# A change to a kernel

A Trainium2 kernel in raw Bass for eight cores. Each change is traced through the code before it is run; then its result is given, and at the end why.

## The inputs

From the reference program:

~~~python
kernel_name = 'mk_seq_postln_d1_jaxref_1024_7c282a'
def setup_inputs(seed: int = 0):
    np.random.seed(seed)
    _w = jnp.asarray
    def _L0_attn_setup():
        import jax, jax.numpy as jnp
        import numpy as np
        DIM = 1024
        NUM_HEADS = 16
        NUM_KV_HEADS = 2
        HEAD_DIM = DIM // NUM_HEADS
        REPEATS = NUM_HEADS // NUM_KV_HEADS
        WINDOW = 256
        HALF = WINDOW // 2
        BATCH, SEQ = (2, 2048)
        key = jax.random.key(seed)
        ks = jax.random.split(key, 9)
        sc = 1.0 / np.sqrt(DIM)
        return {'x': jax.random.normal(ks[0], (BATCH, SEQ, DIM), jnp.float32), 'Wq': jax.random.normal(ks[1], (DIM, NUM_HEADS * HEAD_DIM), jnp.float32) * sc, 'bq': jax.random.normal(ks[2], (NUM_HEADS * HEAD_DIM,), jnp.float32) * 0.01, 'Wk': jax.random.normal(ks[3], (DIM, NUM_KV_HEADS * HEAD_DIM), jnp.float32) * sc, 'bk': jax.random.normal(ks[4], (NUM_KV_HEADS * HEAD_DIM,), jnp.float32) * 0.01, 'Wv': jax.random.normal(ks[5], (DIM, NUM_KV_HEADS * HEAD_DIM), jnp.float32) * sc, 'bv': jax.random.normal(ks[6], (NUM_KV_HEADS * HEAD_DIM,), jnp.float32) * 0.01, 'Wo': jax.random.normal(ks[7], (DIM, DIM), jnp.float32) * sc, 'bo': jax.random.normal(ks[8], (DIM,), jnp.float32) * 0.01}
    _L0_attn_in = _L0_attn_setup()
    def _L0_ffn_setup():
        import jax, jax.numpy as jnp
        import numpy as np
        OUT_FEATURES = 512
        IN_FEATURES = 512
        def _unfold_tt(G1, G2):
            W = jnp.einsum('abcd,cefg->abefdg', G1, G2)
            return W.reshape(OUT_FEATURES, IN_FEATURES)
        key = jax.random.key(seed)
        ks = jax.random.split(key, 5)
        std = np.sqrt(2.0 / IN_FEATURES).astype(np.float32)
        x = jax.random.normal(ks[0], (8, 4096, 2 * IN_FEATURES), dtype=jnp.float32)
        G1_R = jax.random.uniform(ks[1], (1, 32, 4, 32), jnp.float32, -std, std)
        G2_R = jax.random.uniform(ks[2], (4, 16, 1, 16), jnp.float32, -std, std)
        G1_I = jax.random.uniform(ks[3], (1, 32, 4, 32), jnp.float32, -std, std)
        G2_I = jax.random.uniform(ks[4], (4, 16, 1, 16), jnp.float32, -std, std)
        bias_real = jnp.zeros((OUT_FEATURES,), jnp.float32)
        bias_imag = jnp.zeros((OUT_FEATURES,), jnp.float32)
        return {'x': x, 'G1_R': G1_R, 'G2_R': G2_R, 'G1_I': G1_I, 'G2_I': G2_I, 'bias_real': bias_real, 'bias_imag': bias_imag}
    _L0_ffn_in = _L0_ffn_setup()
    _d = {
        "L0_attn_x": _L0_attn_in["x"],
        "L0_attn_Wq": _L0_attn_in["Wq"],
        "L0_attn_bq": _L0_attn_in["bq"],
        "L0_attn_Wk": _L0_attn_in["Wk"],
        "L0_attn_bk": _L0_attn_in["bk"],
        "L0_attn_Wv": _L0_attn_in["Wv"],
        "L0_attn_bv": _L0_attn_in["bv"],
        "L0_attn_Wo": _L0_attn_in["Wo"],
        "L0_attn_bo": _L0_attn_in["bo"],
        "L0_ffn_G1_R": _L0_ffn_in["G1_R"],
        "L0_ffn_G2_R": _L0_ffn_in["G2_R"],
        "L0_ffn_G1_I": _L0_ffn_in["G1_I"],
        "L0_ffn_G2_I": _L0_ffn_in["G2_I"],
        "L0_ffn_bias_real": _L0_ffn_in["bias_real"],
        "L0_ffn_bias_imag": _L0_ffn_in["bias_imag"],
    }
    _x0 = _d["L0_attn_x"]
    _d["L0_attn_x"] = jax.random.normal(jax.random.fold_in(jax.random.key(seed), 1), (16, 2048, 1024), dtype=_x0.dtype)
    del _x0
    return _d
~~~

## The kernel

This version passes the check below. Parts that the changes do not touch are left out, as marked.

~~~python
import numpy as np
import ml_dtypes
import concourse.bass as bass
import concourse.mybir as mybir
from concourse.ap import AP
from concourse.bass_utils import run_bass_kernel_spmd
F32 = mybir.dt.float32
BF16 = mybir.dt.bfloat16
AF = mybir.ActivationFunctionType
ALU = mybir.AluOpType
D = 1024
NT = 32
SEQT = 16
NG = 8
Q_END = NT - 4
K3 = Q_END - 4
XW = 1536
EPS = 1e-5
SHIFT = -32.0
KTW = 18 * 128
VBW = 18 * 130
BLOCKS = [0, 2, 1]
EXPOS = {0: 0, 2: 2048, 1: 4096}
# ... lines 24 to 33 left out
def build_nc():
    nc = bass.Bass("TRN2", target_bir_lowering=False)
    def dram_in(name, shape, dt=F32):
        return nc.dram_tensor(name, shape, dt, kind="ExternalInput").ap()
    x_d = dram_in("x", [NT * 128, D])
    xt_d = dram_in("xt", [NT * 128, D])
    wq_d = dram_in("wq", [128, 8 * D])
    bq_d = dram_in("bq", [128, 8])
    wk_d = dram_in("wk", [128, D])
    bk_d = dram_in("bk", [128, 1])
    wv_d = dram_in("wv", [128, D])
    bv_d = dram_in("bv", [128])
    wo_d = dram_in("wo", [128, 8 * D])
    bo_d = dram_in("bo", [D])
    g_d = dram_in("g", [128, 576])
    beta_d = dram_in("beta", [D])
    mask_d = dram_in("mask", [128, 256], BF16)
    dmask_d = dram_in("dmask", [128, 512], BF16)
    ident_d = dram_in("ident", [128, 128], BF16)
    y_d = nc.dram_tensor("y", [NT * 128, D], F32, kind="ExternalOutput").ap()
    def sb(name, cols, dt):
        return nc.alloc_sbuf_tensor(name, [128, cols], dt).ap()
    wq_sb = sb("wq_sb", 8192, BF16)
    wo_sb = sb("wo_sb", 8192, BF16)
    wk_sb = sb("wk_sb", 1024, BF16)
    wv_sb = sb("wv_sb", 1024, BF16)
# ... lines 60 to 62 left out
    wd = sb("wd", 2048, BF16)
    wsn = sb("wsn", 2048, BF16)
    XT = sb("XT", 2 * 4096, BF16)
    QT = sb("QT", 2 * 4096, BF16)
    KT = sb("KT", 2 * KTW, BF16)
    VB = sb("VB", 2 * VBW, BF16)
    EX = sb("EX", 2 * 6144, BF16)
    attn = sb("attn", 2 * D, BF16)
    attnT = sb("attnT", 2 * D, BF16)
    xr = sb("xr", 4 * D, F32)
    x1 = sb("x1", 2 * D, BF16)
    x1T = sb("x1T", 2 * XW, BF16)
    xb = sb("xb", 4 * D, F32)
# ... lines 76 to 86 left out
    nm2 = sb("nm2", 4, F32)
    nb1 = sb("nb1", 4, F32)
    nb2 = sb("nb2", 4, F32)
    bq_sb = sb("bq_sb", 8, F32)
    bk_sb = sb("bk_sb", 1, F32)
    bv_b = sb("bv_b", 128, F32)
    bo_b = sb("bo_b", D, F32)
    beta_b = sb("beta_b", D, F32)
    shift = sb("shift", 1, F32)
    eps = sb("eps", 1, F32)
    mask = sb("mask_s", 256, BF16)
    dmask = sb("dmask_s", 512, BF16)
    ident = sb("ident_s", 128, BF16)
    gb = sb("gb", 576, BF16)
    gexp = xb.bitcast(BF16)
    pS = nc.alloc_psum_tensor("pS", [128, 2048], F32).ap()
    pW = nc.alloc_psum_tensor("pW", [128, 2048], F32).ap()
    def ap(base, offset, dims):
        return AP(base.tensor, offset, dims)
    def sem(name):
        return nc.alloc_semaphore(name)
    d_dmask = sem("d_dmask")
    d_const = sem("d_const")
    d_ident = sem("d_ident")
    d_mask = sem("d_mask")
    d_bo = sem("d_bo")
    d_beta = sem("d_beta")
    d_gates = sem("d_gates")
    d_wk = sem("d_wk")
    d_x0 = [sem(f"d_x0_{i}") for i in range(2)]
    act_h = sem("act_h")
    d_wv = sem("d_wv")
    d_wq = [sem(f"d_wq{i}") for i in range(8)]
    d_wo = [sem("d_wo0"), sem("d_wo1")]
    d_xr = [sem(f"d_xr{i}") for i in range(4)]
    d_y = [sem(f"d_y{i}") for i in range(4)]
    d_xt = [sem(f"d_xt{i}") for i in range(8)]
    d_at = [sem(f"d_at{i}") for i in range(2)]
    d_x1t = [sem(f"d_x1t{i}") for i in range(2)]
    pe_w = sem("pe_w")
    pe_s = sem("pe_s")
    pe_a = sem("pe_a")
    act_w = sem("act_w")
# ... lines 130 to 138 left out
    dve_w = sem("dve_w")
# ... lines 140 to 148 left out
    gp_i = sem("gp_i")
    gp_r = sem("gp_r")
    gp_b = sem("gp_b")
    gp_x1 = sem("gp_x1")
    head = [("K", 0), ("V", 0), ("Q", 0), ("Q", 1), ("Q", 2)] + [("G", n) for n in range(4, 8)] + [("Q", n) for n in range(3, 8)]
    wlist = [(u, (n % 4,)) for n, u in enumerate(head)]
    for i in range(NT):
        g, j = i // 4, i % 4
        p, o, r = i - 1, i - 2, i - 4
        S = [(("S", 3 * i + k), (4, 5, 6, 7)) for k in range(3)]
        A = [(("A", 2 * p + k), (2, 3)) for k in range(2)] if p >= 0 else []
        Q = [(("Q", n), (b,)) for n, b in q_chunks(i)]
        V = [(("V", (g + 1) * 4 + j), (2,))]
        K = [(("K", g + 1), (3,))] if j == 0 else []
        if r < 0:
            O = [(("O", 2 * o + k), (k,)) for k in range(2)] if o >= 0 else []
            if i == 0:
                G = [(("G", n), ((n + 2) % 4,)) for n in range(4)]
                wlist += G[:2] + S[:1] + Q[:1] + S[1:2] + Q[1:] + V + S[2:] + K + G[2:]
            elif i == 1:
                wlist += S[:1] + A[:1] + Q[:1] + S[1:2] + A[1:] + Q[1:2] + S[2:] + Q[2:] + V
            elif i == 2:
# ... lines 171 to 173 left out
        elif i < Q_END:
            F = [(("F", 2 * r), (2,)), (("F", 2 * r + 1), (3,)), (("H", r), (1,))]
            O = [(("O", 2 * o + k), (k,)) for k in range(2)]
            wlist += S[:1] + A[:1] + Q[:1] + A[1:] + Q[1:] + S[1:2] + F + S[2:] + O[:1] + V + K + O[1:]
        else:
            F = [(("F", 2 * r + k), (k,)) for k in range(2)]
            O = [(("O", 2 * o + k), (k,)) for k in range(2)]
# ... lines 181 to 187 left out
    wpos, wbank, wempty, wfree = {}, {}, {}, {}
# ... lines 189 to 195 left out
        wbank[u] = banks[0]
# ... lines 197 to 202 left out
    def emptied(u):
        return wempty[u]
# ... lines 205 to 210 left out
    ACT_OUT = list(range(N1))
# ... lines 212 to 217 left out
    def out_done(t):
        if t in ACT_OUT:
            return act_o, ACT_OUT.index(t) + 1
        return dve_o, t + 1 - sum(a < t for a in ACT_OUT)
    def stat_count(k, t):
        return order.index((k, t)) + 1
    def vready(t):
        return emptied(("V", 0 if t < 4 else t))
    def bank(u):
        b = wbank[u]
        return (pW if b < 4 else pS)[:, b % 4 * 512:(b % 4 + 1) * 512]
    def strided(u, offset, dims):
        b = wbank[u]
        return ap(pW if b < 4 else pS, b % 4 * 512 + offset, [[2048, 128]] + dims)
    with nc.Block() as blk:
        @blk.sync
        def _(sp):
            sp.dma_start(xb[:, 0:D], wk_d).then_inc(d_wk, 16)
            for t in range(2):
                sp.dma_start(xb[:, (t + 1) * D:(t + 2) * D],
                             xt_d[t * 128:(t + 1) * 128, :]).then_inc(d_x0[t], 16)
            sp.dma_start(bk_sb, bk_d).then_inc(d_const, 16)
            sp.dma_start(bv_b, ap(bv_d, 0, [[0, 128], [1, 128]])).then_inc(d_const, 16)
            sp.dma_start(dmask, dmask_d).then_inc(d_dmask, 16)
            sp.dma_start(bq_sb, bq_d).then_inc(d_const, 16)
            sp.wait_ge(d_xt[3], 16)
            sp.dma_start(mask, mask_d).then_inc(d_mask, 16)
            sp.dma_start(ident, ident_d).then_inc(d_ident, 16)
            def load_r(t):
                sp.dma_start(xr[:, t % 4 * D:(t % 4 + 1) * D],
                             x_d[t * 128:(t + 1) * 128, :]).then_inc(d_xr[t % 4], 16)
            def attn_t(p):
                sp.wait_ge(dve_n, 2 * p + 2)
                if p >= 2:
                    sp.wait_ge(pe_w, wpos[("O", 2 * (p - 2) + 1)] + 1)
# ... lines 253 to 260 left out
            def store(r):
                sp.wait_ge(*out_done(r))
                sp.dma_start(y_d[r * 128:(r + 1) * 128, :],
                             xb[:, r % 4 * D:(r % 4 + 1) * D]).then_inc(d_y[r % 4], 16)
            sp.wait_ge(d_wo[0], 2 * 16)
            sp.dma_start(bo_b, ap(bo_d, 0, [[0, 128], [1, D]])).then_inc(d_bo, 16)
            load_r(0)
            load_r(1)
            for s in range(1, NT):
# ... lines 270 to 295 left out
        def _(gp):
            def load_x(t):
                gp.dma_start(XT[:, t % 8 * 1024:(t % 8 + 1) * 1024],
                             xt_d[t * 128:(t + 1) * 128, :]).then_inc(d_xt[t % 8], 16)
            gp.dma_start(wv_sb, wv_d).then_inc(d_wv, 16)
            load_x(2)
            load_x(3)
            for t in range(8):
                gp.dma_start(wq_sb[:, t * 1024:(t + 1) * 1024],
                             wq_d[:, t * 1024:(t + 1) * 1024]).then_inc(d_wq[t], 16)
                if t == 0:
                    gp.dma_start(gb, g_d).then_inc(d_gates, 16)
            for t in range(4, 8):
                load_x(t)
            for h in range(2):
                for q in range(2):
                    o = h * 4096 + q * 2048
                    gp.dma_start(wo_sb[:, o:o + 2048], wo_d[:, o:o + 2048]).then_inc(d_wo[h], 16)
            gp.memset(KT[:, 0:128], 0.0)
            gp.memset(KT[:, 17 * 128:19 * 128], 0.0)
            gp.memset(KT[:, 35 * 128:36 * 128], 0.0).then_inc(gp_i, 1)
            for i in range(NT + 3):
                t = i + 8
                if t < NT:
                    gp.wait_ge(pe_w, wpos[("V", t - 8 if t >= 12 else 0)] + 1)
                    gp.wait_ge(pe_w, wpos[("Q", (t // 4 - 2) * 8 + 7)] + 1)
                    load_x(t)
                r1, o = i - 3, i - 1
                if 0 <= r1 < NT:
                    if i == 3:
                        gp.wait_ge(d_beta, 16)
                        gp.wait_ge(pe_w, wpos[("G", 3)] + 1)
                    if r1 in GP_X1:
                        gp.wait_ge(act_r1, r1 + 1)
                        gp.wait_ge(d_x1t[r1 % 2], r1 // 2 * 16)
                        gp.tensor_scalar(x1[:, r1 % 2 * D:(r1 % 2 + 1) * D], xr[:, r1 % 4 * D:(r1 % 4 + 1) * D],
                                         mv1[:, r1 % 4 * 2:r1 % 4 * 2 + 1], rs1[:, r1 % 4:r1 % 4 + 1],
                                         ALU.subtract, ALU.mult).then_inc(gp_x1, 1)
                    gp.wait_ge(*x1_done(r1))
                    if i < NT:
                        gp.wait_ge(dve_m, 2 * i + 1)
                    if r1 >= 4:
                        gp.wait_ge(d_y[r1 % 4], r1 // 4 * 16)
                    gp.tensor_tensor(xb[:, r1 % 4 * D:(r1 % 4 + 1) * D], x1[:, r1 % 2 * D:(r1 % 2 + 1) * D],
                                     beta_b, ALU.add).then_inc(gp_b, 1)
                if 0 <= o < NT:
                    if i == 1:
                        gp.wait_ge(d_bo, 16)
                    gp.wait_ge(d_xr[o % 4], (o // 4 + 1) * 16)
                    if i < NT:
                        gp.wait_ge(dve_m, 2 * i + 2)
                    gp.tensor_tensor(xr[:, o % 4 * D:(o % 4 + 1) * D], xr[:, o % 4 * D:(o % 4 + 1) * D],
                                     bo_b, ALU.add).then_inc(gp_r, 1)
        @blk.tensor
        def _(pe):
            def take_w(u):
                for done, n in sorted(wfree[u], key=lambda f: f[1]):
                    pe.wait_ge(done, n)
                return bank(u)
            def gates(n):
                m, dc = n // 4, n % 4
                if dc == 0:
                    pe.wait_ge(d_gates, 16)
                    pe.wait_ge(dve_g, 2 - m)
                p = take_w(("G", n))
                product = gexp if m == 0 else EX
                for e in range(16):
                    i = pe.matmul(p[:, e * 32:(e + 1) * 32],
                                  product[:, e * 512 + dc * 128:e * 512 + (dc + 1) * 128],
                                  gb[:, m * 32:(m + 1) * 32], start=True, stop=True)
                i.then_inc(pe_w, 1)
            def rhs_x(g, c):
                return ap(XT, g % 2 * 4096 + c * 128, [[8192, 128], [1024, 4], [1, 128]])
            def k_proj(g):
                p = take_w(("K", g))
                for c in range(8):
                    i = pe.matmul(p, wk_sb[:, c * 128:(c + 1) * 128], rhs_x(g, c), start=c == 0, stop=c == 7)
                i.then_inc(pe_w, 1)
            def v_tile(p, col, t):
                for c in range(8):
                    i = pe.matmul(p[:, col:col + 128],
                                  XT[:, t // 4 % 2 * 4096 + t % 4 * 1024 + c * 128:
                                     t // 4 % 2 * 4096 + t % 4 * 1024 + (c + 1) * 128],
                                  wv_sb[:, c * 128:(c + 1) * 128], start=c == 0, stop=c == 7)
                return i
            def q_proj(n):
                g, t = n // 8, n % 8
                p = take_w(("Q", n))
                for c in range(8):
                    i = pe.matmul(p, wq_sb[:, t * 1024 + c * 128:t * 1024 + (c + 1) * 128], rhs_x(g, c),
                                  start=c == 0, stop=c == 7)
                i.then_inc(pe_w, 1)
            def scores(s, k):
                c = BLOCKS[k]
                take_w(("S", 3 * s + k))
                b, sl = s // SEQT, s % SEQT
                for pair in range(2):
                    for gq in range(2):
                        i = pe.matmul(pS[:, pair * 1024 + gq * 512:pair * 1024 + (gq + 1) * 512],
                                      KT[64 * gq:64 * gq + 64,
                                         b * KTW + (sl + c) * 128:b * KTW + (sl + c + 1) * 128],
                                      ap(QT, 64 * gq * 8192 + s // 4 % 2 * 4096 + pair * 2048 + s % 4 * 128,
                                         [[8192, 64], [512, 4], [1, 128]]),
                                      start=True, stop=True, tile_position=(64 * gq, 0))
                i.then_inc(pe_s, 1)
            def av(p, pair):
                b, sl = p // SEQT, p % SEQT
                if pair == 0:
                    pe.wait_ge(dve_m, 2 * p + 2)
                    pe.wait_ge(act_e, 3 * p + 3)
                    pe.wait_ge(*vready(min(p + 1, b * SEQT + SEQT - 1)))
                u = ("A", 2 * p + pair)
                take_w(u)
                for gq in range(2):
                    for c in range(3):
                        for hh in range(4):
                            e0 = p % 2 * 6144 + EXPOS[c] + pair * 1024 + gq * 512 + hh * 128
                            v0 = b * VBW + (sl + c) * 130 + gq * 65
                            i = pe.matmul(strided(u, gq * 512 + hh * 65, [[1, 65]]),
                                          EX[:, e0:e0 + 128], VB[:, v0:v0 + 65],
                                          start=c == 0 and hh == 0, stop=c == 2 and hh == 3)
                i.then_inc(pe_a, 1)
            def ffn(r, half):
                if half == 0:
                    if r < N1:
                        pe.wait_ge(d_x1t[r % 2], (r // 2 + 1) * 16)
                    else:
                        pe.wait_ge(*emptied(("T", 1)))
                p = take_w(("F", 2 * r + half))
                for c in range(8):
                    if half == 0:
                        w = wrt if c < 4 else witn
                    else:
                        w = wit if c < 4 else wrt
                    i = pe.matmul(p, x1T[:, r % 2 * XW + c * 128:r % 2 * XW + (c + 1) * 128],
                                  w[:, c % 4 * 512:(c % 4 + 1) * 512], start=c == 0, stop=c == 7)
                i.then_inc(pe_w, 1)
# ... lines 433 to 453 left out
            def wo(p, half):
                if half == 0:
                    if p < N1:
                        pe.wait_ge(d_at[p % 2], (p // 2 + 1) * 16)
                    else:
                        pe.wait_ge(*emptied(("T", 0)))
                if p == 0:
                    pe.wait_ge(d_wo[half], 2 * 16)
                ps = take_w(("O", 2 * p + half))
                for c in range(8):
                    i = pe.matmul(ps, attnT[:, p % 2 * D + c * 128:p % 2 * D + (c + 1) * 128],
                                  wo_sb[:, half * 4096 + c * 512:half * 4096 + (c + 1) * 512],
                                  start=c == 0, stop=c == 7)
                i.then_inc(pe_w, 1)
            pk = take_w(("K", 0))
            pv = take_w(("V", 0))
            for t in range(4):
                if t < 2:
                    pe.wait_ge(act_h, t + 2)
                else:
                    pe.wait_ge(d_xt[t], 16)
                for c in range(8):
                    i = pe.matmul(pk[:, t * 128:(t + 1) * 128], wk_sb[:, c * 128:(c + 1) * 128],
                                  XT[:, t * 1024 + c * 128:t * 1024 + (c + 1) * 128], start=c == 0, stop=c == 7)
                if t == 0:
                    pe.wait_ge(d_wv, 16)
                if t == 3:
                    i.then_inc(pe_w, 1)
                i = v_tile(pv, t * 128, t)
            i.then_inc(pe_w, 1)
            for n in range(8):
                if n == 3:
                    for m in range(4, 8):
                        gates(m)
                pe.wait_ge(d_wq[n], 16)
                q_proj(n)
            gates(0)
            gates(1)
            pe.wait_ge(dve_i, 1)
            pe.wait_ge(gp_i, 1)
            for s in range(NT):
                p, o, r = s - 1, s - 2, s - 4
# ... lines 496 to 498 left out
                if s == 0 or j == 3 and s + 1 < NT:
                    pe.wait_ge(*emptied(("K", (s + 1) // 4)))
                if j == 0 and s < Q_END:
                    new_x = [(d_xt[t % 8], (t // 8 + (1 if t % 8 >= 2 else 0)) * 16) for t in range(4 * g + 4, 4 * g + 8)]
                else:
                    new_x = []
                scores(s, 0)
                if p >= 0:
                    av(p, 0)
                if s < Q_END:
                    for landed, n in new_x:
                        pe.wait_ge(landed, n)
                    t = (g + 1) * 4 + j
                    q = [n for n, b in q_chunks(s)]
                    q_proj(q[0])
                    if s == 0:
                        scores(0, 1)
                        q_proj(q[1])
                        v_tile(take_w(("V", t)), 0, t).then_inc(pe_w, 1)
                        scores(0, 2)
                        k_proj(1)
                        gates(2)
                        gates(3)
                    elif r < 0:
                        scores(s, 1)
                        av(p, 1)
# ... lines 525 to 531 left out
                        v_tile(take_w(("V", t)), 0, t).then_inc(pe_w, 1)
# ... lines 533 to 543 left out
                        v_tile(take_w(("V", t)), 0, t).then_inc(pe_w, 1)
# ... lines 545 to 555 left out
            def transposes(n, src, slot):
                p = take_w(("T", n)).bitcast(BF16)
                for c in range(8):
                    i = pe.transpose(p[:, c * 128:(c + 1) * 128],
                                     src[:, slot * D + c * 128:slot * D + (c + 1) * 128], ident)
                i.then_inc(pe_w, 1)
            av(N1, 0)
            av(N1, 1)
            ffn(N4, 0)
            ffn(N4, 1)
            pe.wait_ge(d_ident, 16)
            pe.wait_ge(*emptied(("A", 2 * N1 + 1)))
            transposes(0, attn, N1 % 2)
            wo(N2, 0)
# ... lines 570 to 582 left out
        def _(act):
            def q_out(n):
                g, t = n // 8, n % 8
                act.wait_ge(pe_w, wpos[("Q", n)] + 1)
                if t == 0 and g >= 2:
                    act.wait_ge(pe_s, 3 * 4 * (g - 1))
                act.activation(QT[:, g % 2 * 4096 + t * 512:g % 2 * 4096 + (t + 1) * 512], bank(("Q", n)),
                               AF.Identity, bias=bq_sb[:, t:t + 1]).then_inc(act_w, 1)
            def k_out(g):
                act.wait_ge(pe_w, wpos[("K", g)] + 1)
                k0 = g // 4 * KTW + (g % 4 * 4 + 1) * 128
                act.activation(KT[:, k0:k0 + 512], bank(("K", g)), AF.Identity, bias=bk_sb).then_inc(act_w, 1)
# ... lines 595 to 606 left out
            def copy_t(n, dst, slot):
                u = ("T", n)
                act.wait_ge(pe_w, wpos[u] + 1)
                act.activation(dst[:, slot:slot + D], bank(u).bitcast(BF16), AF.Copy).then_inc(act_w, 1)
# ... lines 611 to 625 left out
            def out_norm(r):
                minus_mean(r, mv2, rs2, act_r2, nm2, nb2)
                act.activation(xb[:, r % 4 * D:(r % 4 + 1) * D], xb[:, r % 4 * D:(r % 4 + 1) * D], AF.Identity,
                               bias=nb2[:, r % 4:r % 4 + 1], scale=rs2[:, r % 4:r % 4 + 1]).then_inc(act_o, 1)
            act.wait_ge(dve_i, 1)
            act.activation(nm1[:, 0:1], eps, AF.Copy)
            act.wait_ge(d_wk, 16)
            act.activation(wk_sb, xb[:, 0:D], AF.Copy).then_inc(act_h, 1)
            for t in range(2):
                act.wait_ge(d_x0[t], 16)
                act.activation(XT[:, t * D:(t + 1) * D], xb[:, (t + 1) * D:(t + 2) * D], AF.Copy).then_inc(act_h, 1)
            act.wait_ge(d_const, 3 * 16)
            k_out(0)
            for n in range(8):
                q_out(n)
            n_ln = 0
            for s in range(NT):
# ... lines 643 to 692 left out
        def _(v):
            def gate_products(m):
                if m == 0:
                    out = ap(gexp, 0, [[8192, 128], [512, 16], [16, 32], [1, 16]])
                else:
                    out = ap(EX, 0, [[2 * 6144, 128], [512, 16], [16, 32], [1, 16]])
                v.tensor_tensor(out, ap(gb, 64 + m * 256, [[576, 128], [16, 16], [0, 32], [1, 16]]),
                                ap(dmask, 0, [[512, 128], [0, 16], [16, 32], [1, 16]]),
                                ALU.mult).then_inc(dve_g, 1)
            def gate_out(n):
                m, dc = n // 4, n % 4
                v.wait_ge(pe_w, wpos[("G", n)] + 1)
                v.tensor_copy(ap(wrt if m == 0 else wit, dc * 512, [[2048, 128], [16, 32], [1, 16]]),
                              ap(pW, wbank[("G", n)] * 512, [[2048, 128], [1, 32], [32, 16]])).then_inc(dve_w, 1)
            def v_out(t, n):
                u = ("V", t)
                v.wait_ge(pe_w, wpos[u] + 1)
                v0 = t // SEQT * VBW + (t % SEQT + 1) * 130
                v.tensor_tensor(ap(VB, v0, [[2 * VBW, 128], [130, n], [65, 2], [1, 64]]),
                                ap(pW, wbank[u] * 512, [[2048, 128], [128, n], [64, 2], [1, 64]]),
                                ap(bv_b, 0, [[128, 128], [0, n], [64, 2], [1, 64]]),
                                ALU.add).then_inc(dve_w, 1)
            def masked(s, k):
                v.wait_ge(act_e, 3 * s + k + 1)
                e = ap(EX, s % 2 * 6144 + 2048 * k, [[2 * 6144, 128], [128, 16], [1, 128]])
                v.tensor_tensor(e, e, ap(mask, k * 128, [[256, 128], [0, 16], [1, 128]]),
                                ALU.mult).then_inc(dve_m, 1)
            def norm(p, pair):
                n = 2 * p + pair + 1
                u = ("A", 2 * p + pair)
                v.wait_ge(pe_a, n)
                rec = Rrec[:, pair * 8:(pair + 1) * 8]
                v.reciprocal(ap(Rrec, pair * 8, [[16, 128], [4, 2], [1, 4]]),
                             strided(u, 64, [[512, 2], [65, 4]])).then_inc(dve_rc, 1)
                v.wait_ge(dve_rc, n)
                if pair == 0 and p >= 2:
                    v.wait_ge(d_at[p % 2], p // 2 * 16)
                v.tensor_tensor(ap(attn, p % 2 * D + pair * 256, [[2 * D, 128], [512, 2], [64, 4], [1, 64]]),
                                strided(u, 0, [[512, 2], [65, 4], [1, 64]]),
                                ap(Rrec, pair * 8, [[16, 128], [4, 2], [1, 4], [0, 64]]),
                                ALU.mult).then_inc(dve_n, 1)
            def residual(u, buf, slot, half, ready, n):
                if half == 0:
                    v.wait_ge(ready, n)
                v.wait_ge(pe_w, wpos[u] + 1)
                b0 = slot * D + half * 512
                v.tensor_tensor(buf[:, b0:b0 + 512], bank(u), buf[:, b0:b0 + 512], ALU.add).then_inc(dve_w, 1)
            def stats(u, buf, slot, half, st):
                v.wait_ge(*emptied(u))
                b0 = slot * D + half * 512
                return v.bn_stats(st[:, half * 6:(half + 1) * 6], buf[:, b0:b0 + 512])
            def aggregate(st, mv, r, done):
                v.bn_aggr(mv[:, r % 4 * 2:r % 4 * 2 + 2], st[:, 0:12]).then_inc(done, 1)
            v.memset(shift, SHIFT)
            v.memset(eps, EPS)
            for b0, n in ((0, 2), (17 * 130, 4), (35 * 130, 2)):
                v.memset(ap(VB, b0, [[2 * VBW, 128], [65, n], [1, 64]]), 0.0)
            v.memset(ap(VB, 64, [[2 * VBW, 128], [65, 72]]), 1.0).then_inc(dve_i, 1)
            v.wait_ge(d_const, 3 * 16)
            v_out(0, 4)
            v.wait_ge(gp_i, 1)
            v.wait_ge(d_gates, 16)
            v.wait_ge(d_dmask, 16)
            gate_products(1)
            for n in range(4, 8):
                gate_out(n)
            gate_products(0)
            for dc in range(4):
                v.wait_ge(*emptied(("G", 4 + dc)))
                v.tensor_scalar(witn[:, dc * 512:(dc + 1) * 512], wit[:, dc * 512:(dc + 1) * 512],
                                -1.0, None, ALU.mult).then_inc(dve_g, 1)
            v.wait_ge(d_mask, 16)
            def f_residual(r, half):
                residual(("F", 2 * r + half), xb, r % 4, half, gp_b, r + 1)
            def x_sum(r):
                v.wait_ge(d_x1t[r % 2], (r // 2 + 1) * 16)
                x0 = r % 2 * XW
                v.tensor_tensor(x1T[:, x0 + 1024:x0 + 1536], x1T[:, x0:x0 + 512], x1T[:, x0 + 512:x0 + 1024],
                                ALU.add).then_inc(dve_xs, 1)
# ... lines 772 to 784 left out
            def f_stats(r, half):
                if half == 0 and r >= 1:
                    v.wait_ge(dve_v2, r)
                i = stats(("H", r) if r < K3 else ("F", 2 * r + half), xb, r % 4, half, st2)
                if half == 1:
                    i.then_inc(dve_st, 1)
                    v.wait_ge(dve_st, stat_count(2, r))
                    if r - 4 in ACT_OUT:
                        v.wait_ge(*out_done(r - 4))
                    aggregate(st2, mv2, r, dve_v2)
            def o_residual(p, half):
                residual(("O", 2 * p + half), xr, p % 4, half, gp_r, p + 1)
# ... lines 797 to 812 left out
            def out_norm(r, c0, c1):
                v.wait_ge(act_r2, r + 1)
                v.tensor_scalar(xb[:, r % 4 * D + c0:r % 4 * D + c1], xb[:, r % 4 * D + c0:r % 4 * D + c1],
                                mv2[:, r % 4 * 2:r % 4 * 2 + 1], rs2[:, r % 4:r % 4 + 1],
                                ALU.subtract, ALU.mult).then_inc(dve_o, 1)
            for s in range(NT):
# ... lines 819 to 822 left out
                    f_stats(r - 1, 1)
                if p >= 0:
                    norm(p, 0)
                if s == 0:
                    gate_out(0)
                    gate_out(1)
                if s < Q_END:
                    masked(s, 0)
                    if p >= 0:
# ... lines 832 to 834 left out
                    if r < 0:
# ... lines 836 to 841 left out
                        if s == 3:
                            o_residual(o, 0)
                        v_out((g + 1) * 4 + j, 1)
                        if s == 0:
                            gate_out(2)
                            gate_out(3)
                        if o == 0:
                            o_residual(o, 0)
                        if o >= 0:
# ... lines 851 to 919 left out
def _consts():
    bf = ml_dtypes.bfloat16
    p = np.arange(128)
    f = np.arange(128)
    left = (p[:, None] >= f[None, :]).astype(np.float32)
    dmask = ((p[:, None] % 32) == (np.arange(512)[None, :] // 16)).astype(np.float32)
    return dict(ident=np.eye(128, dtype=np.float32).astype(bf),
                mask=np.concatenate([left, 1.0 - left], axis=1).astype(bf),
                dmask=dmask.astype(bf))
def _in_maps(L0_attn_x, L0_attn_Wq, L0_attn_bq, L0_attn_Wk, L0_attn_bk,
             L0_attn_Wv, L0_attn_bv, L0_attn_Wo, L0_attn_bo,
             L0_ffn_G1_R, L0_ffn_G2_R, L0_ffn_G1_I, L0_ffn_G2_I,
             L0_ffn_bias_real, L0_ffn_bias_imag):
    def arr(a):
        return np.asarray(a, dtype=np.float32)
    def con(a):
        return np.ascontiguousarray(a)
    x = con(arr(L0_attn_x))
    def by_part(w):
        return w.reshape(8, 128, w.shape[1]).transpose(1, 0, 2)
    perm = np.concatenate([np.concatenate([np.arange(64 * t, 64 * t + 64),
                                           np.arange(512 + 64 * t, 512 + 64 * t + 64)])
                           for t in range(8)])
    shared = dict(
        wq=con(by_part(arr(L0_attn_Wq)[:, perm]).reshape(128, 8, 8, 128).transpose(0, 2, 1, 3).reshape(128, 8192)),
        bq=con(arr(L0_attn_bq)[perm].reshape(8, 128).T),
        wk=con(by_part(arr(L0_attn_Wk)).reshape(128, 1024)), bk=con(arr(L0_attn_bk).reshape(128, 1)),
        wv=con(by_part(arr(L0_attn_Wv)).reshape(128, 1024)), bv=con(arr(L0_attn_bv)),
        wo=con(by_part(arr(L0_attn_Wo)).reshape(128, 8, 2, 512).transpose(0, 2, 1, 3).reshape(128, 8192)), bo=con(arr(L0_attn_bo)),
        g=con(np.concatenate([arr(L0_ffn_G1_R).reshape(32, 128).T, arr(L0_ffn_G1_I).reshape(32, 128).T,
                              np.repeat(arr(L0_ffn_G2_R).reshape(4, 256), 32, axis=0),
                              np.repeat(arr(L0_ffn_G2_I).reshape(4, 256), 32, axis=0)], axis=1)),
        beta=con(np.concatenate([arr(L0_ffn_bias_real), arr(L0_ffn_bias_imag)])),
        **_consts())
    xt = x.reshape(8, NT, 128, 8, 128).transpose(0, 1, 4, 3, 2).reshape(8, NT * 128, D)
    return [dict(x=con(x[2 * c:2 * c + 2].reshape(4096, 1024)), xt=con(xt[c]), **shared) for c in range(8)]
def kernel(**inputs):
    nc = build_nc()
    in_maps = _in_maps(**inputs)
    res = run_bass_kernel_spmd(nc, in_maps, core_ids=list(range(8)))
    out = np.concatenate([r["y"].reshape(2, 2048, 1024) for r in res.results], axis=0)
    return out
~~~

## The check

Each version is built for the chip and then run in the instruction-level simulator with its race detector on. The run must end, and the outputs must be finite and agree with the reference within bounds. A version can fail by a data race, a semaphore race, a deadlock, NaN or inf, wrong values, a read of memory that it has not written, or a refusal by the build. The simulator fills memory that was never written with NaN and refuses most reads of bytes that still belong to an earlier tile.

## Change 1, to the kernel above

~~~diff
--- before.py
+++ after.py
@@ -38,18 +38,13 @@
     x_d = dram_in("x", [NT * 128, D])
     xt_d = dram_in("xt", [NT * 128, D])
     wq_d = dram_in("wq", [128, 8 * D])
-    bq_d = dram_in("bq", [128, 8])
     wk_d = dram_in("wk", [128, D])
-    bk_d = dram_in("bk", [128, 1])
     wv_d = dram_in("wv", [128, D])
-    bv_d = dram_in("bv", [128])
     wo_d = dram_in("wo", [128, 8 * D])
     bo_d = dram_in("bo", [D])
-    g_d = dram_in("g", [128, 576])
+    cst_d = dram_in("cst", [128, 713])
     beta_d = dram_in("beta", [D])
-    mask_d = dram_in("mask", [128, 256], BF16)
-    dmask_d = dram_in("dmask", [128, 512], BF16)
-    ident_d = dram_in("ident", [128, 128], BF16)
+    tables_d = dram_in("tables", [128, 896], BF16)
     y_d = nc.dram_tensor("y", [NT * 128, D], F32, kind="ExternalOutput").ap()
     def sb(name, cols, dt):
         return nc.alloc_sbuf_tensor(name, [128, cols], dt).ap()
@@ -87,34 +82,37 @@
     nm2 = sb("nm2", 4, F32)
     nb1 = sb("nb1", 4, F32)
     nb2 = sb("nb2", 4, F32)
-    bq_sb = sb("bq_sb", 8, F32)
-    bk_sb = sb("bk_sb", 1, F32)
-    bv_b = sb("bv_b", 128, F32)
+    cst = sb("cst_s", 713, F32)
+    bq_sb = cst[:, 576:584]
+    bk_sb = cst[:, 584:585]
     bo_b = sb("bo_b", D, F32)
     beta_b = sb("beta_b", D, F32)
     shift = sb("shift", 1, F32)
     eps = sb("eps", 1, F32)
-    mask = sb("mask_s", 256, BF16)
-    dmask = sb("dmask_s", 512, BF16)
-    ident = sb("ident_s", 128, BF16)
+    tables = sb("tables_s", 896, BF16)
+    ident = tables[:, 768:896]
     gb = sb("gb", 576, BF16)
-    gexp = xb.bitcast(BF16)
+    EXf = EX.bitcast(F32)
+    st_wk = wd.bitcast(F32)
+    st_x = [xb[:, t * D:(t + 1) * D] for t in range(4)]
+    st_wq = [xr[:, t * D:(t + 1) * D] for t in range(4)]
+    st_wq += [EXf[:, 4096:5120], EXf[:, 5120:6144], attn.bitcast(F32), attnT.bitcast(F32)]
+    st_wv = x1.bitcast(F32)
     pS = nc.alloc_psum_tensor("pS", [128, 2048], F32).ap()
     pW = nc.alloc_psum_tensor("pW", [128, 2048], F32).ap()
     def ap(base, offset, dims):
         return AP(base.tensor, offset, dims)
     def sem(name):
         return nc.alloc_semaphore(name)
-    d_dmask = sem("d_dmask")
-    d_const = sem("d_const")
-    d_ident = sem("d_ident")
-    d_mask = sem("d_mask")
+    d_cst = sem("d_cst")
+    d_tables = sem("d_tables")
     d_bo = sem("d_bo")
     d_beta = sem("d_beta")
-    d_gates = sem("d_gates")
     d_wk = sem("d_wk")
-    d_x0 = [sem(f"d_x0_{i}") for i in range(2)]
+    d_x0 = [sem(f"d_x0_{i}") for i in range(4)]
     act_h = sem("act_h")
+    dve_h = sem("dve_h")
+    dve_gb = sem("dve_gb")
     d_wv = sem("d_wv")
     d_wq = [sem(f"d_wq{i}") for i in range(8)]
     d_wo = [sem("d_wo0"), sem("d_wo1")]
@@ -150,8 +148,9 @@
     gp_r = sem("gp_r")
     gp_b = sem("gp_b")
     gp_x1 = sem("gp_x1")
-    head = [("K", 0), ("V", 0), ("Q", 0), ("Q", 1), ("Q", 2)] + [("G", n) for n in range(4, 8)] + [("Q", n) for n in range(3, 8)]
-    wlist = [(u, (n % 4,)) for n, u in enumerate(head)]
+    wlist = [(("G", 4 + n), (1 + n,)) for n in range(4)] + [(("K", 0), (0,))]
+    wlist += [(("G", n), (b,)) for n, b in enumerate((5, 6, 7, 4))]
+    wlist += [(("Q", n), ((n + 1) % 4,)) for n in range(8)] + [(("V", 0), (1,))]
     for i in range(NT):
         g, j = i // 4, i % 4
         p, o, r = i - 1, i - 2, i - 4
@@ -163,8 +162,7 @@
         if r < 0:
             O = [(("O", 2 * o + k), (k,)) for k in range(2)] if o >= 0 else []
             if i == 0:
-                G = [(("G", n), ((n + 2) % 4,)) for n in range(4)]
-                wlist += G[:2] + S[:1] + Q[:1] + S[1:2] + Q[1:] + V + S[2:] + K + G[2:]
+                wlist += S[:1] + Q[:1] + S[1:2] + Q[1:] + V + S[2:] + K
             elif i == 1:
                 wlist += S[:1] + A[:1] + Q[:1] + S[1:2] + A[1:] + Q[1:2] + S[2:] + Q[2:] + V
             elif i == 2:
@@ -232,17 +230,14 @@
     with nc.Block() as blk:
         @blk.sync
         def _(sp):
-            sp.dma_start(xb[:, 0:D], wk_d).then_inc(d_wk, 16)
-            for t in range(2):
-                sp.dma_start(xb[:, (t + 1) * D:(t + 2) * D],
-                             xt_d[t * 128:(t + 1) * 128, :]).then_inc(d_x0[t], 16)
-            sp.dma_start(bk_sb, bk_d).then_inc(d_const, 16)
-            sp.dma_start(bv_b, ap(bv_d, 0, [[0, 128], [1, 128]])).then_inc(d_const, 16)
-            sp.dma_start(dmask, dmask_d).then_inc(d_dmask, 16)
-            sp.dma_start(bq_sb, bq_d).then_inc(d_const, 16)
-            sp.wait_ge(d_xt[3], 16)
-            sp.dma_start(mask, mask_d).then_inc(d_mask, 16)
-            sp.dma_start(ident, ident_d).then_inc(d_ident, 16)
+            sp.dma_start(cst, cst_d).then_inc(d_cst, 16)
+            sp.dma_start(tables, tables_d).then_inc(d_tables, 16)
+            sp.dma_start(st_wk, wk_d).then_inc(d_wk, 16)
+            for t in range(4):
+                sp.dma_start(st_x[t], xt_d[t * 128:(t + 1) * 128, :]).then_inc(d_x0[t], 16)
+            for n in range(8):
+                sp.dma_start(st_wq[n], wq_d[:, n * 1024:(n + 1) * 1024]).then_inc(d_wq[n], 16)
+            sp.dma_start(st_wv, wv_d).then_inc(d_wv, 16)
             def load_r(t):
                 sp.dma_start(xr[:, t % 4 * D:(t % 4 + 1) * D],
                              x_d[t * 128:(t + 1) * 128, :]).then_inc(d_xr[t % 4], 16)
@@ -263,6 +258,8 @@
                 sp.dma_start(y_d[r * 128:(r + 1) * 128, :],
                              xb[:, r % 4 * D:(r % 4 + 1) * D]).then_inc(d_y[r % 4], 16)
             sp.wait_ge(d_wo[0], 2 * 16)
+            sp.wait_ge(act_h, 9)
+            sp.wait_ge(dve_h, 5)
             sp.dma_start(bo_b, ap(bo_d, 0, [[0, 128], [1, D]])).then_inc(d_bo, 16)
             load_r(0)
             load_r(1)
@@ -297,23 +294,17 @@
             def load_x(t):
                 gp.dma_start(XT[:, t % 8 * 1024:(t % 8 + 1) * 1024],
                              xt_d[t * 128:(t + 1) * 128, :]).then_inc(d_xt[t % 8], 16)
-            gp.dma_start(wv_sb, wv_d).then_inc(d_wv, 16)
-            load_x(2)
-            load_x(3)
-            for t in range(8):
-                gp.dma_start(wq_sb[:, t * 1024:(t + 1) * 1024],
-                             wq_d[:, t * 1024:(t + 1) * 1024]).then_inc(d_wq[t], 16)
-                if t == 0:
-                    gp.dma_start(gb, g_d).then_inc(d_gates, 16)
+            gp.memset(KT[:, 0:128], 0.0)
+            gp.memset(KT[:, 17 * 128:19 * 128], 0.0)
+            gp.memset(KT[:, 35 * 128:36 * 128], 0.0).then_inc(gp_i, 1)
+            gp.wait_ge(d_wq[6], 16)
             for t in range(4, 8):
                 load_x(t)
+            gp.wait_ge(pe_w, wpos[("G", 3)] + 1)
             for h in range(2):
                 for q in range(2):
                     o = h * 4096 + q * 2048
                     gp.dma_start(wo_sb[:, o:o + 2048], wo_d[:, o:o + 2048]).then_inc(d_wo[h], 16)
-            gp.memset(KT[:, 0:128], 0.0)
-            gp.memset(KT[:, 17 * 128:19 * 128], 0.0)
-            gp.memset(KT[:, 35 * 128:36 * 128], 0.0).then_inc(gp_i, 1)
             for i in range(NT + 3):
                 t = i + 8
                 if t < NT:
@@ -324,7 +315,6 @@
                 if 0 <= r1 < NT:
                     if i == 3:
                         gp.wait_ge(d_beta, 16)
-                        gp.wait_ge(pe_w, wpos[("G", 3)] + 1)
                     if r1 in GP_X1:
                         gp.wait_ge(act_r1, r1 + 1)
                         gp.wait_ge(d_x1t[r1 % 2], r1 // 2 * 16)
@@ -355,10 +345,9 @@
             def gates(n):
                 m, dc = n // 4, n % 4
                 if dc == 0:
-                    pe.wait_ge(d_gates, 16)
                     pe.wait_ge(dve_g, 2 - m)
                 p = take_w(("G", n))
-                product = gexp if m == 0 else EX
+                product = wo_sb if m == 0 else EX
                 for e in range(16):
                     i = pe.matmul(p[:, e * 32:(e + 1) * 32],
                                   product[:, e * 512 + dc * 128:e * 512 + (dc + 1) * 128],
@@ -466,29 +455,30 @@
                                   start=c == 0, stop=c == 7)
                 i.then_inc(pe_w, 1)
             pk = take_w(("K", 0))
-            pv = take_w(("V", 0))
-            for t in range(4):
-                if t < 2:
-                    pe.wait_ge(act_h, t + 2)
-                else:
-                    pe.wait_ge(d_xt[t], 16)
+            def k_tile(t):
+                pe.wait_ge(act_h, t + 2)
                 for c in range(8):
                     i = pe.matmul(pk[:, t * 128:(t + 1) * 128], wk_sb[:, c * 128:(c + 1) * 128],
                                   XT[:, t * 1024 + c * 128:t * 1024 + (c + 1) * 128], start=c == 0, stop=c == 7)
-                if t == 0:
-                    pe.wait_ge(d_wv, 16)
-                if t == 3:
-                    i.then_inc(pe_w, 1)
-                i = v_tile(pv, t * 128, t)
-            i.then_inc(pe_w, 1)
+                return i
+            k_tile(0)
+            k_tile(1)
+            for m in range(4, 8):
+                gates(m)
+            k_tile(2)
+            k_tile(3).then_inc(pe_w, 1)
+            for m in range(4):
+                gates(m)
             for n in range(8):
-                if n == 3:
-                    for m in range(4, 8):
-                        gates(m)
-                pe.wait_ge(d_wq[n], 16)
+                if n % 2 == 0:
+                    pe.wait_ge(act_h, 6 + n // 2)
+                else:
+                    pe.wait_ge(dve_h, (n + 1) // 2)
                 q_proj(n)
-            gates(0)
-            gates(1)
+            pe.wait_ge(dve_h, 5)
+            pv = take_w(("V", 0))
+            v_tile(pv, 0, 0)
+            v_tile(pv, 128, 1)
             pe.wait_ge(dve_i, 1)
             pe.wait_ge(gp_i, 1)
             for s in range(NT):
@@ -499,10 +489,13 @@
                 if s == 0 or j == 3 and s + 1 < NT:
                     pe.wait_ge(*emptied(("K", (s + 1) // 4)))
                 if j == 0 and s < Q_END:
-                    new_x = [(d_xt[t % 8], (t // 8 + (1 if t % 8 >= 2 else 0)) * 16) for t in range(4 * g + 4, 4 * g + 8)]
+                    new_x = [(d_xt[t % 8], (t // 8 + (1 if t % 8 >= 4 else 0)) * 16) for t in range(4 * g + 4, 4 * g + 8)]
                 else:
                     new_x = []
                 scores(s, 0)
+                if s == 0:
+                    v_tile(pv, 256, 2)
+                    v_tile(pv, 384, 3).then_inc(pe_w, 1)
                 if p >= 0:
                     av(p, 0)
                 if s < Q_END:
@@ -517,8 +510,6 @@
                         v_tile(take_w(("V", t)), 0, t).then_inc(pe_w, 1)
                         scores(0, 2)
                         k_proj(1)
-                        gates(2)
-                        gates(3)
                     elif r < 0:
                         scores(s, 1)
                         av(p, 1)
@@ -563,7 +554,6 @@
             av(N1, 1)
             ffn(N4, 0)
             ffn(N4, 1)
-            pe.wait_ge(d_ident, 16)
             pe.wait_ge(*emptied(("A", 2 * N1 + 1)))
             transposes(0, attn, N1 % 2)
             wo(N2, 0)
@@ -630,13 +620,24 @@
             act.wait_ge(dve_i, 1)
             act.activation(nm1[:, 0:1], eps, AF.Copy)
             act.wait_ge(d_wk, 16)
-            act.activation(wk_sb, xb[:, 0:D], AF.Copy).then_inc(act_h, 1)
-            for t in range(2):
+            act.activation(wk_sb, st_wk, AF.Copy).then_inc(act_h, 1)
+            for t in range(4):
                 act.wait_ge(d_x0[t], 16)
-                act.activation(XT[:, t * D:(t + 1) * D], xb[:, (t + 1) * D:(t + 2) * D], AF.Copy).then_inc(act_h, 1)
-            act.wait_ge(d_const, 3 * 16)
+                act.activation(XT[:, t * D:(t + 1) * D], st_x[t], AF.Copy).then_inc(act_h, 1)
+            def cast_wq(n):
+                act.wait_ge(d_wq[n], 16)
+                act.activation(wq_sb[:, n * 1024:(n + 1) * 1024], st_wq[n], AF.Copy).then_inc(act_h, 1)
+            cast_wq(0)
+            act.wait_ge(d_cst, 16)
             k_out(0)
-            for n in range(8):
+            cast_wq(2)
+            q_out(0)
+            q_out(1)
+            cast_wq(4)
+            q_out(2)
+            q_out(3)
+            cast_wq(6)
+            for n in range(4, 8):
                 q_out(n)
             n_ln = 0
             for s in range(NT):
@@ -693,29 +694,29 @@
         def _(v):
             def gate_products(m):
                 if m == 0:
-                    out = ap(gexp, 0, [[8192, 128], [512, 16], [16, 32], [1, 16]])
+                    out = ap(wo_sb, 0, [[8192, 128], [512, 16], [16, 32], [1, 16]])
                 else:
                     out = ap(EX, 0, [[2 * 6144, 128], [512, 16], [16, 32], [1, 16]])
                 v.tensor_tensor(out, ap(gb, 64 + m * 256, [[576, 128], [16, 16], [0, 32], [1, 16]]),
-                                ap(dmask, 0, [[512, 128], [0, 16], [16, 32], [1, 16]]),
+                                ap(tables, 0, [[896, 128], [0, 16], [16, 32], [1, 16]]),
                                 ALU.mult).then_inc(dve_g, 1)
             def gate_out(n):
                 m, dc = n // 4, n % 4
                 v.wait_ge(pe_w, wpos[("G", n)] + 1)
                 v.tensor_copy(ap(wrt if m == 0 else wit, dc * 512, [[2048, 128], [16, 32], [1, 16]]),
-                              ap(pW, wbank[("G", n)] * 512, [[2048, 128], [1, 32], [32, 16]])).then_inc(dve_w, 1)
+                              strided(("G", n), 0, [[1, 32], [32, 16]])).then_inc(dve_w, 1)
             def v_out(t, n):
                 u = ("V", t)
                 v.wait_ge(pe_w, wpos[u] + 1)
                 v0 = t // SEQT * VBW + (t % SEQT + 1) * 130
                 v.tensor_tensor(ap(VB, v0, [[2 * VBW, 128], [130, n], [65, 2], [1, 64]]),
                                 ap(pW, wbank[u] * 512, [[2048, 128], [128, n], [64, 2], [1, 64]]),
-                                ap(bv_b, 0, [[128, 128], [0, n], [64, 2], [1, 64]]),
+                                ap(cst, 585, [[713, 128], [0, n], [64, 2], [1, 64]]),
                                 ALU.add).then_inc(dve_w, 1)
             def masked(s, k):
                 v.wait_ge(act_e, 3 * s + k + 1)
                 e = ap(EX, s % 2 * 6144 + 2048 * k, [[2 * 6144, 128], [128, 16], [1, 128]])
-                v.tensor_tensor(e, e, ap(mask, k * 128, [[256, 128], [0, 16], [1, 128]]),
+                v.tensor_tensor(e, e, ap(tables, 512 + k * 128, [[896, 128], [0, 16], [1, 128]]),
                                 ALU.mult).then_inc(dve_m, 1)
             def norm(p, pair):
                 n = 2 * p + pair + 1
@@ -748,20 +749,33 @@
             for b0, n in ((0, 2), (17 * 130, 4), (35 * 130, 2)):
                 v.memset(ap(VB, b0, [[2 * VBW, 128], [65, n], [1, 64]]), 0.0)
             v.memset(ap(VB, 64, [[2 * VBW, 128], [65, 72]]), 1.0).then_inc(dve_i, 1)
-            v.wait_ge(d_const, 3 * 16)
-            v_out(0, 4)
-            v.wait_ge(gp_i, 1)
-            v.wait_ge(d_gates, 16)
-            v.wait_ge(d_dmask, 16)
+            v.wait_ge(d_cst, 16)
+            v.tensor_copy(gb, cst[:, 0:576]).then_inc(dve_gb, 1)
+            v.wait_ge(d_tables, 16)
+            v.wait_ge(dve_gb, 1)
             gate_products(1)
-            for n in range(4, 8):
+            gate_products(0)
+            def cast(dst, src, landed):
+                v.wait_ge(landed, 16)
+                v.tensor_copy(dst, src).then_inc(dve_h, 1)
+            def cast_wq(n):
+                cast(wq_sb[:, n * 1024:(n + 1) * 1024], st_wq[n], d_wq[n])
+            gate_out(4)
+            gate_out(5)
+            cast_wq(1)
+            gate_out(6)
+            gate_out(7)
+            cast_wq(3)
+            for n in range(4):
                 gate_out(n)
-            gate_products(0)
+            cast_wq(5)
+            cast_wq(7)
+            cast(wv_sb, st_wv, d_wv)
             for dc in range(4):
                 v.wait_ge(*emptied(("G", 4 + dc)))
                 v.tensor_scalar(witn[:, dc * 512:(dc + 1) * 512], wit[:, dc * 512:(dc + 1) * 512],
                                 -1.0, None, ALU.mult).then_inc(dve_g, 1)
-            v.wait_ge(d_mask, 16)
+            v_out(0, 4)
             def f_residual(r, half):
                 residual(("F", 2 * r + half), xb, r % 4, half, gp_b, r + 1)
             def x_sum(r):
@@ -823,9 +837,6 @@
                     f_stats(r - 1, 1)
                 if p >= 0:
                     norm(p, 0)
-                if s == 0:
-                    gate_out(0)
-                    gate_out(1)
                 if s < Q_END:
                     masked(s, 0)
                     if p >= 0:
@@ -842,9 +853,6 @@
                         if s == 3:
                             o_residual(o, 0)
                         v_out((g + 1) * 4 + j, 1)
-                        if s == 0:
-                            gate_out(2)
-                            gate_out(3)
                         if o == 0:
                             o_residual(o, 0)
                         if o >= 0:
@@ -923,9 +931,7 @@
     f = np.arange(128)
     left = (p[:, None] >= f[None, :]).astype(np.float32)
     dmask = ((p[:, None] % 32) == (np.arange(512)[None, :] // 16)).astype(np.float32)
-    return dict(ident=np.eye(128, dtype=np.float32).astype(bf),
-                mask=np.concatenate([left, 1.0 - left], axis=1).astype(bf),
-                dmask=dmask.astype(bf))
+    return dict(tables=np.concatenate([dmask, left, 1.0 - left, np.eye(128, dtype=np.float32)], axis=1).astype(bf))
 def _in_maps(L0_attn_x, L0_attn_Wq, L0_attn_bq, L0_attn_Wk, L0_attn_bk,
              L0_attn_Wv, L0_attn_bv, L0_attn_Wo, L0_attn_bo,
              L0_ffn_G1_R, L0_ffn_G2_R, L0_ffn_G1_I, L0_ffn_G2_I,
@@ -942,13 +948,14 @@
                            for t in range(8)])
     shared = dict(
         wq=con(by_part(arr(L0_attn_Wq)[:, perm]).reshape(128, 8, 8, 128).transpose(0, 2, 1, 3).reshape(128, 8192)),
-        bq=con(arr(L0_attn_bq)[perm].reshape(8, 128).T),
-        wk=con(by_part(arr(L0_attn_Wk)).reshape(128, 1024)), bk=con(arr(L0_attn_bk).reshape(128, 1)),
-        wv=con(by_part(arr(L0_attn_Wv)).reshape(128, 1024)), bv=con(arr(L0_attn_bv)),
+        wk=con(by_part(arr(L0_attn_Wk)).reshape(128, 1024)),
+        wv=con(by_part(arr(L0_attn_Wv)).reshape(128, 1024)),
         wo=con(by_part(arr(L0_attn_Wo)).reshape(128, 8, 2, 512).transpose(0, 2, 1, 3).reshape(128, 8192)), bo=con(arr(L0_attn_bo)),
-        g=con(np.concatenate([arr(L0_ffn_G1_R).reshape(32, 128).T, arr(L0_ffn_G1_I).reshape(32, 128).T,
+        cst=con(np.concatenate([arr(L0_ffn_G1_R).reshape(32, 128).T, arr(L0_ffn_G1_I).reshape(32, 128).T,
                               np.repeat(arr(L0_ffn_G2_R).reshape(4, 256), 32, axis=0),
-                              np.repeat(arr(L0_ffn_G2_I).reshape(4, 256), 32, axis=0)], axis=1)),
+                              np.repeat(arr(L0_ffn_G2_I).reshape(4, 256), 32, axis=0),
+                                arr(L0_attn_bq)[perm].reshape(8, 128).T, arr(L0_attn_bk).reshape(128, 1),
+                                np.broadcast_to(arr(L0_attn_bv), (128, 128))], axis=1)),
         beta=con(np.concatenate([arr(L0_ffn_bias_real), arr(L0_ffn_bias_imag)])),
         **_consts())
     xt = x.reshape(8, NT, 128, 8, 128).transpose(0, 1, 4, 3, 2).reshape(8, NT * 128, D)
~~~

### Trace

1. Hunks in order.
- DRAM inputs: `bq`, `bk`, `bv`, `g` become `cst` [128, 713] F32; `mask`, `dmask`, `ident` become `tables` [128, 896] BF16.
- SBUF: `cst`, `tables`; fp32 staging views over `wd`, `xb`, `xr`, `EX`, `attn`, `attnT`, `x1`; `gexp` goes.
- Semaphores: `d_cst`, `d_tables`, `dve_h`, `dve_gb` come, `d_x0` grows to 4; five go.
- `wlist`: new head; G 4..7 in banks 1..4, G 0..3 in banks 5, 6, 7, 4.
- SP: loads of constants, wk, four x tiles, wq, wv; two waits before `bo_b`.
- GpSimd: memsets first, `d_wq[6]` wait, wo loads after G3; one later wait removed.
- PE: `k_tile`, gates early, V0 split around `scores(0, 0)`, `new_x` threshold 4, ident wait removed.
- ACT and DVE: fp32 to bf16 casts, new order; gate products for m=0 in `wo_sb`.
- Host: concatenated inputs.

2. Packed layouts. `g` is 32+32+256+256 = 576 columns, bq ends at 584, bk at 585, bv at 713. The kernel reads `cst[:, 576:584]`, `cst[:, 584:585]` and offset 585 with row 713. `tables` holds dmask 0..511, left 512..639, its complement 640..767, eye 768..895. `masked` reads at 512 + k*128 for k 0 and 1, and ident starts at 768. All agree, and every `ap` uses the new row length.

3. View sizes. `wd`, `attn`, `attnT` and `x1` have 2048 BF16 columns, so 1024 fp32 each. `EXf` has 6144; its slices 4096:5120 and 5120:6144 are BF16 columns 8192..12287. `gate_products(1)` fills 16*512 = 8192 columns, 0..8191, so the incoming DMAs do not touch it. SP copies carry no cast (fp32 to fp32, BF16 to BF16); the Trainium skill ties casting DMA to GpSimd, where the wo and x casts remain.
Space: `cst` is 2852 bytes against 548 before and `tables` 1792 against 1792, so growth is 2304 bytes. The large printed buffers with these come to about 198,500 bytes of roughly 212,900 usable; the small statistics tiles cannot fill 14 KB.

4. Banks and `pe_w`. PE increments: G4..G7 give 1..4, K0 gives 5, G0..G3 give 6..9, Q0..Q7 give 10..17, V0 gives 18. The new `wlist` lists the same order; S lies after V0 in the list while PE issues `scores(0, 0)` before V0's last tiles, but S increments `pe_s`. V0 still precedes Q of s=0.
Emptying order: DVE does gate_out 4, 5, 6, 7, 0..3, then `v_out(0, 4)`; ACT does K0, Q0..Q7. Each agrees with the list, so counts taken from it fit. The table-building lines (189 to 195 and 197 to 202) are left out.
Reuse: Q0..Q2 follow G4..G6 in banks 1..3, Q3 follows K0 in bank 0, Q4..Q7 follow Q0..Q3, V0 follows Q4 in bank 1. G3 follows G7 in bank 4; S0 follows G0..G3 in 4..7. `take_w` is called for each one. `gate_out` now uses `strided`, which picks pS for banks 4 to 7.

5. Accumulation. K0 stays in bank 0 while gates use other banks, so no gate clears K0's bits. Each `k_tile` finishes its own 128 columns before the next start. V tiles 0 and 1 finish before scores, and tiles 2 and 3 start their own columns in bank 1 afterwards. A start clears written-bits, not data, as the Trainium skill's PSUM page states, so finished columns survive.

6. Could the head deadlock? ACT: wk gives `act_h` 1, x tiles 2..5, `cast_wq(0)` 6, then `k_out(0)` needs `pe_w` 5. PE reaches K0 with `act_h` 5 and `dve_g` 1, neither of which needs K0. DVE issues both gate products before the first gate_out, so `gates(0)` finds `dve_g` 2. G3 needs gate_out(7), which sits behind only `cast_wq(1)`, a bare SP load.
Q waits: n=0, 2, 4, 6 need `act_h` 6, 7, 8, 9; n=1, 3, 5, 7 need `dve_h` 1..4. `cast_wq(4)` follows q_out(1), available after Q1; `cast_wq(6)` follows q_out(3), available after Q3. `cast_wq(5)` follows gate_out(3), done before Q0. V0 needs `dve_h` 5. DVE's `v_out(0, 4)` waits for V0, whose preceding scores need gate_out(3), earlier on DVE. No cycle closes.

7. Is staging overwritten too soon? SP waits `act_h` 9 and `dve_h` 5 before `load_r(0)`: 1+4+4 ACT casts and 4+1 DVE casts, among them all the readers of `xr`. ACT's s=1 exponentials reach EX columns 6144 up through `pe_s`, and PE passed both cast counts before any score. s=0 overwrites 0..6143 after PE's gates 4..7. `attn` is first written by norm(0) after `pe_a`, and `attnT` by the transpose DMA on SP after its waits. `x1` and `xb` are rewritten only behind wo and the first layer norm, which follow PE's waits. For `wd`, the writer is on a left-out line; the printed GpSimd code does not write it, and DVE after gate_out(0) is behind PE's `act_h` 5, hence behind the wk cast.

8. `wo_sb` as gate product: DVE writes it before `dve_g` 2, PE reads it in G0..G3, and GpSimd waits `pe_w` 9 before the four wo loads. `wo` still waits `d_wo[half]` 32. The removed GpSimd wait at i == 3 protected `gexp` in `xb`, which no longer exists.

9. Removed landing waits. bk and bq: ACT waits `d_cst`. bv: DVE waits `d_cst`. dmask and masks: DVE waits `d_tables`. gb: DVE copies it, waits `dve_gb`, and PE's `dve_g` wait follows. ident on PE: `dve_g` 1 came after DVE's `d_tables` wait, so that load has landed before any transpose. wv: PE waits `dve_h` 5. The DVE `gp_i` wait went, but the KT memsets have PE as reader, which keeps its own; `k_out(0)` writes columns 128..639 while memsets cover 0..127 and 2176 up.

10. XT counts. GpSimd no longer loads tiles 2 and 3, so slots 0..3 first load at t=8. `new_x`: t=4..7 need 16; t=8..11 need 16; t=12 needs 32; t=28 needs 64, its fourth load in slot 4 (4, 12, 20, 28). `load_x(8)` waits V0 (18) and Q7 (17), after K0 too, so no early tile is still being read.

11. The wait that exposes QT to `scores(0, 0)` is on left-out lines 496 to 498, untouched, and counts ACT's Q evacuations, whose order is kept. Values: bf16 casts replace casting DMAs, with equivalent rounding scale.

12. Weighing. No fault is found. The riskiest new access is staging wq in `xr`, closed by `sp.wait_ge(act_h, 9)` and `sp.wait_ge(dve_h, 5)`; next is `wo_sb` as scratch, closed by the `wpos[("G", 3)] + 1` wait. The residue is the left-out bank table and the unseen `wd` writer. The forecast is a pass.

Verdict before the run: it passes the check (chance of passing: 88 in 100).

### Result

The version passed the check. It also gave the right result on a Trainium2 chip.

## Why change 1 passed

A near version failed with a data race:

~~~text
PsumBankConflict: PSUM bank conflict (core 0): Activation READ(pW) and the earlier PE WRITE(pW) both use PSUM bank 4, partitions 0-31, and nothing orders them: the earlier instruction is PE instruction #96 and engine Activation is only synchronized with PE instructions through #32.
Prior Instruction I-770 :  PE Matmult out=[dt.float32@pW_set+384:[[2048, 128], [1, 128]]] in=[dt.bfloat16@XT_set+3968:[[8192, 128], [1, 128]], dt.bfloat16@wk_sb_set+896:[[1024, 128], [1, 128]]] start_tensor_calc=False stop_tensor_calc=True tile_size=(128, 128) tile_position=(0, 0)  update:S[pe_w]++1
[cut]
~~~

From that version to this one:

~~~diff
--- before.py
+++ after.py
@@ -149,5 +149,5 @@
     gp_b = sem("gp_b")
     gp_x1 = sem("gp_x1")
-    wlist = [(("K", 0), (0,))] + [(("G", 4 + n), (1 + n,)) for n in range(4)]
+    wlist = [(("G", 4 + n), (1 + n,)) for n in range(4)] + [(("K", 0), (0,))]
     wlist += [(("G", n), (b,)) for n, b in enumerate((5, 6, 7, 4))]
     wlist += [(("Q", n), ((n + 1) % 4,)) for n in range(8)] + [(("V", 0), (1,))]
~~~

The easiest break was the head's order of `pe_w` increments. `k_out(0)` waits `wpos[("K", 0)] + 1` on a shared counter, so the position of K0 in `wlist` must equal its place among PE's increments. PE issues `k_tile(0)`, `k_tile(1)`, four `gates` for G4..G7, then `k_tile(2)` and `k_tile(3).then_inc(pe_w, 1)`: K0 is the fifth increment. The line that keeps it right is `wlist = [(("G", 4 + n), (1 + n,)) for n in range(4)] + [(("K", 0), (0,))]`.

The near version listed K0 first, by the printed pattern giving a wait for 1, which G4 meets. The message fits: two K tiles (16 matmuls) and G4 (16) make #32, the last PE instruction Activation was synchronized with. G5..G7 (48) and two more K tiles (16) make #96, the named `pe_w` matmul on `wk_sb`. Activation read `pW` while K0's last writes were unordered. The bank 4 of the message is `pW` bank 0, likely because `pS` is allocated first. The rule comes from code and message; the Trainium skill adds that two engines colliding on one bank and quadrant raise an error and return wrong data.

The trace in hindsight. Step 4 decided it: it counted G4..G7 as 1..4 and K0 as 5, and matched them to `wlist`.

Step 3 is false in "The large printed buffers with these come to about 198,500 bytes": printed declarations give about 186,200; the rest matches `wrt`, `wit` and `witn` at 4096 bytes each, whose declarations are not printed. Step 6 is false in "sits behind only `cast_wq(1)`": gate_out 4, 5 and 6 and both gate products also precede gate_out(7); none of them needs G3, so no cycle results. Step 6 is also false in "`cast_wq(5)` follows gate_out(3), done before Q0": PE issues G3 before Q0, but Q0 waits only for `act_h` 6 and for gate_out(4) to empty bank 1, so gate_out(3) may finish later; it needs only G3, so again no cycle results.

Steps 4, 7 and 11 rested on left-out lines: the bank table, the `wd` writer and the wait before `scores(0, 0)`. The pass settles those for the simulator, and the right result on the chip supports them there.

To carry over. When PE work is reordered under one shared counter whose wait values come from a separate list, recount PE's `then_inc` order against that list, placing a unit split around others at its last matmul.
